# A change to a kernel

A Trainium2 kernel in raw Bass. Each change is traced through the code before it is run; then its result is given, and at the end why.

## The inputs

From the reference program:

~~~python
kernel_name = 'mk_gnn_ffn_d1_gnn_r8_7a94a8'
_drawn_inputs = setup_inputs
def setup_inputs(seed: int=0):
    np.random.seed(seed)
    _w = jnp.asarray
    def _rec_inputs():
        import jax
        import jax.numpy as jnp
        _gk = jax.random.key(seed)
        x = -0.0003713 + 1 * jax.random.normal(jax.random.fold_in(_gk, 1), (6250, 256), jnp.float32)
        src = jax.random.randint(jax.random.fold_in(_gk, 2), (100000,), 0, 6250, jnp.int32)
        dst = jnp.minimum((6250 * jax.random.uniform(jax.random.fold_in(_gk, 3), (100000,)) ** 2.0).astype(jnp.int32), 49999)
        _o = jnp.argsort(dst, stable=True)
        src = src[_o]
        dst = dst[_o]
        return (x, src, dst)
    x, src, dst = _rec_inputs()
    def _L0_gnn_setup():
        import jax, jax.numpy as jnp
        import numpy as np
        N, E, D_IN, D_OUT = (6250, 200000, 256, 256)
        key = jax.random.key(seed)
        k1, k2, k3, k4, k5, k6 = jax.random.split(key, 6)
        x = jax.random.normal(k1, (N, D_IN), dtype=jnp.float32)
        edge_index = jax.random.randint(k2, (2, E), 0, N, dtype=jnp.int64)
        s = 1.0 / np.sqrt(D_IN)
        W1 = jax.random.uniform(k3, (D_OUT, D_IN), minval=-s, maxval=s, dtype=jnp.float32)
        b1 = jax.random.uniform(k4, (D_OUT,), minval=-s, maxval=s, dtype=jnp.float32)
        W2 = jax.random.uniform(k5, (D_OUT, D_IN), minval=-s, maxval=s, dtype=jnp.float32)
        b2 = jax.random.uniform(k6, (D_OUT,), minval=-s, maxval=s, dtype=jnp.float32)
        return {'x': x, 'W1': W1, 'b1': b1, 'W2': W2, 'b2': b2, 'edge_index': edge_index}
    _L0_gnn_all = _L0_gnn_setup()
    _L0_gnn_in = {k: v for k, v in _L0_gnn_all.items() if k in ('W1', 'b1', 'W2', 'b2')}
    del _L0_gnn_all
    def _L0_ffn_setup():
        import jax, jax.numpy as jnp
        import numpy as np
        B, S, D, H, E, K = (8, 1024, 256, 1024, 8, 2)
        key = jax.random.key(seed)
        ks = jax.random.split(key, 7)
        s_in = 1.0 / np.sqrt(D)
        s_hid = 1.0 / np.sqrt(H)
        return {'x': jax.random.normal(ks[0], (B, S, D), dtype=jnp.float32), 'Wg': jax.random.uniform(ks[1], (E, D), jnp.float32, -s_in, s_in), 'bg': jax.random.uniform(ks[2], (E,), jnp.float32, -s_in, s_in), 'W1': jax.random.uniform(ks[3], (E, H, D), jnp.float32, -s_in, s_in), 'b1': jax.random.uniform(ks[4], (E, H), jnp.float32, -s_in, s_in), 'W2': jax.random.uniform(ks[5], (E, D, H), jnp.float32, -s_hid, s_hid), 'b2': jax.random.uniform(ks[6], (E, D), jnp.float32, -s_hid, s_hid)}
    _L0_ffn_all = _L0_ffn_setup()
    _L0_ffn_in = {k: v for k, v in _L0_ffn_all.items() if k in ('Wg', 'bg', 'W1', 'b1', 'W2', 'b2')}
    del _L0_ffn_all
    return {'x': x, 'src': src, 'dst': dst, 'L0_gnn_W1': _L0_gnn_in['W1'], 'L0_gnn_b1': _L0_gnn_in['b1'], 'L0_gnn_W2': _L0_gnn_in['W2'], 'L0_gnn_b2': _L0_gnn_in['b2'], 'L0_ffn_Wg': _L0_ffn_in['Wg'], 'L0_ffn_bg': _L0_ffn_in['bg'], 'L0_ffn_W1': _L0_ffn_in['W1'], 'L0_ffn_b1': _L0_ffn_in['b1'], 'L0_ffn_W2': _L0_ffn_in['W2'], 'L0_ffn_b2': _L0_ffn_in['b2']}
def setup_inputs(seed=0):
    import zlib
    import numpy as np
    out = dict(_drawn_inputs(seed))
    spreads = {}
    factors = {'L0_ffn_b1': 6.405, 'L0_ffn_b2': 5.036}
    for name, (base, spread) in spreads.items():
        noise = np.random.default_rng([zlib.crc32(name.encode()), seed]).standard_normal(out[name].shape)
        drawn = base * np.exp(spread * noise) if base else spread * noise
        out[name] = jnp.asarray(drawn.astype(out[name].dtype))
    for name, factor in factors.items():
        out[name] = (out[name] * factor).astype(out[name].dtype)
    return out
~~~

## The kernel

This version passes the check below. Parts that the changes do not touch are left out, as marked.

~~~python
from contextlib import ExitStack
import concourse.bass as bass
from concourse import mybir
ALU = mybir.AluOpType
ACT = mybir.ActivationFunctionType
AX = mybir.AxisListType
F32 = mybir.dt.float32
F16 = mybir.dt.float16
I32 = mybir.dt.int32
ENG = mybir.EngineType
P = 128
N = 6250
D = 256
DK = D // P
H = 1024
HB = H // P
E = 8
K = 2
EDGES = 100000
NT = -(-N // P)
TAIL = N - (NT - 1) * P
U = 7
NB = NT // U
NP = NT * P
W = D + 1
EPS = 1e-5
EP = 125
EC = EDGES // EP
COLS = [128, 176, 240, 256]
NG = len(COLS)
COL0 = [sum(COLS[:g]) for g in range(NG + 1)]
HALVES = 2
UNIT = HALVES * P
UNITS = [-(-EP * c // UNIT) for c in COLS]
UNIT0 = [sum(UNITS[:g]) for g in range(NG + 1)]
CH = [HALVES * u for u in UNITS]
SEGS = [-(-(u + NT - 1) // 8) * 8 for u in UNITS]
SEG0 = [sum(SEGS[:g]) for g in range(NG + 1)]
RUN = SEGS[0:NG - 1] + [UNITS[NG - 1] + NT - 1]
ALL = SEG0[NG - 1] + RUN[NG - 1]
CHMAX, UMAX, SMAX = max(CH), max(UNITS), max(SEGS)
COUNTS = 1023
assert SEG0[NG] <= COUNTS
RU = 8
BACK = 4
WIDE = 16
BW = NT + 1
TH = WIDE // 2 * BW
RT = [c // WIDE for c in COLS]
RT0 = [sum(RT[:g]) for g in range(NG + 1)]
OH0 = [2 * a for a in RT0]
PC = 8
BY_ACT = 4
FIRST_PLACED = (33, 50)
PT = [c // PC for c in COLS]
PT0 = [sum(PT[:g]) for g in range(NG + 1)]
OHB = 3
QUAD = 4
SEG_BANKS = (0, 1, 2, 3, 6, 7)
NPS = len(SEG_BANKS)
YB = 12
AHEAD = 10
BY_DVE = 4
LAG = 2
FAR = 4
PB = 3
def parts_of(span):
    a, b = 8 * span // 100, 42 * span // 100
    return (0, a), a + LAG + 1, (a + LAG + 2, b), b + LAG + 1, (b + LAG + 2, span - FAR + LAG)
COUNT, START, RANK, WHERE, PLACE = zip(*(parts_of(n - 16) for n in SEGS[0:NG - 1]))
TABLE = [(r[1] + 6, r[1] + 10, r[1] + 14, n - 15, n - 11, n - 7) for r, n in zip(RANK, SEGS)]
SELF = (4, 118)
PAIRS = -(-NT // 2)
STEPS = 2 * PAIRS + 4
def blocks_of(p):
    return range(2 * p, min(2 * p + 2, NT))
def added_in(t):
    return 2 * (t // 2) + 5
FIRST = UNITS[NG - 1] - 3
DRAIN = FIRST + NT + 18
TINY = 1e-30
assert SELF[1] + 4 <= FIRST
UE = U * E
CHUNK = [0, 14, 35, 42, 49]
NCH = len(CHUNK) - 1
LATE = 35
TC = 7
RX = 3
NA = 10
RING3 = SEG0[NG - 1] + FIRST
RANKED = 32
LATE_BESIDE = {0: range(35, 37), 1: range(37, 42), 2: range(42, 47), 3: range(47, 49)}
TAKEN = (3, 8)
def bank_of(n):
    return SEG_BANKS[n % NPS] if n < RING3 else (n - RING3) % 3
def free_after(n):
    return n - NPS + 1 if n < RING3 else max(RING3, n - 3 + 1)
NOWHERE = 1 << 20
T = 128
TT = T // P
def most_blocks(n, buckets, size):
    return (n + buckets * (size - 1)) // size
TILES = most_blocks(K * N, E, T)
TILES += TILES % 2
SLOTS = TILES * T
SC = SLOTS // P
COLS_E = K * NT
TX = -(-COLS_E // TC)
FB = CHUNK[1]
COLS_A = K * FB
TA = COLS_A // TC
SB = SC - NA
assert NA * T + E * (T - 1) <= COLS_A * P and COLS_A % TC == 0 and NA % 2 == 0 and TT == 1
def scaled_before(g, c):
    return PT0[g] * PC + c - (PC - BY_ACT) * PT[0] if g else c // PC * BY_ACT + c % PC
class Count:
    def __init__(self):
        self.k = 0
    def value(self):
        return self.k
    def up(self):
        self.k += 1
        return self.k
def share(window, total, k):
    a, b = window
    if not a <= k < b:
        return range(0)
    return range(total * (k - a) // (b - a), total * (k - a + 1) // (b - a))
def gnn_moe(nc, x, xt, src, dst, gw1t, gw2t, gb1, gb2, wgt, bg, w1, b1, w2, b2, out):
    ytab = nc.dram_tensor("ytab", [NP, D], F32, kind="Internal").ap()
    xtab = nc.dram_tensor("xtab", [NP + 1, D], F32, kind="Internal").ap()
    ptab = nc.dram_tensor("ptab", [K * NP, 1], F32, kind="Internal").ap()
    xtab_a = nc.dram_tensor("xtab_a", [FB * P + 1, D], F32, kind="Internal").ap()
    ptab_a = nc.dram_tensor("ptab_a", [COLS_A * P, 1], F32, kind="Internal").ap()
    with ExitStack() as ctx:
        def sb(name, shape, dt=F32):
            return ctx.enter_context(nc.sbuf_tensor(name, shape, dt))
        def sem(name):
            return ctx.enter_context(nc.semaphore(name))
        bank = [ctx.enter_context(nc.psum_tensor(f"bank{i}", [P, 512], F32)) for i in range(8)]
# ... lines 141 to 144 left out
        before = sb("before", [P, P])
# ... lines 146 to 168 left out
        ROOM = 23100
# ... lines 170 to 177 left out
        def take16(n):
            return take(-(-n // 2), F16)[:, 0:n]
# ... lines 180 to 235 left out
        XT = 4
# ... lines 237 to 285 left out
        FREED = -(-a // W)
        FREED_X = -(-(a + 2 * TT * D) // W)
        G = range(NG)
# ... lines 289 to 335 left out
        def row_of(t):
            return node[:, t, :]
        def tile_x(j):
            return (j * TC, 0, NA) if j < TA else ((j - TA) * TC, NA, SC)
        def hidden_bank(j, m):
            return bank[1 + (j * HB + m) % 3] if isinstance(j, int) and j < NA else bank[1 + m % 4]
        def out_bank(j, b):
            return bank[7] if isinstance(j, int) and j < NA else bank[5 + b]
        def loaded(eng, table, a, n, top_value):
            _, at = nc.values_load_multi_w_load_instructions(
                table[0:1, a:a + n], engines=[eng], min_val=0, max_val=top_value,
                skip_runtime_bounds_check_because="the table's own making bounds it")
            return at
# ... lines 349 to 353 left out
            def store_y(j):
                n = min(4, NT - 4 * j)
                sp.wait_ge(s_y, 4 * j + n)
                b = j % 3
                sp.dma_start(y_v[:, 4 * j:4 * j + n, :], ybuf[:, 4 * b:4 * b + n, :]).then_inc(s_yst[b], 16)
# ... lines 359 to 398 left out
            def stored_late(blocks):
                for t in blocks:
                    sp.wait_ge(s_xn2, t + 1)
                    sp.dma_start(xt_v[t], xn[:, t % U, :]).then_inc(s_xst[t % U], 16)
# ... lines 403 to 443 left out
            def count_up(tile, pattern, start=0, down_lanes=0):
                pool.iota(tile, pattern=pattern, base=start, channel_multiplier=down_lanes,
                          allow_small_or_imprecise_dtypes=True).then_inc(s_const, 1)
# ... lines 447 to 461 left out
            def triangle(tile, of, op, a, down_lanes):
                pool.affine_select(out=tile, in_=of, compare_op=op, fill=0.0, base=0,
                                   pattern=[[a, P]], channel_multiplier=down_lanes).then_inc(s_const, 1)
# ... lines 465 to 469 left out
            def means(i):
                at = slice(i * U, (i + 1) * U)
                pool.wait_ge(s_sumx, i + 1)
                pool.tensor_scalar(less_mean[:, at], total[:, at], -1.0 / D, None, ALU.mult).then_inc(s_lm, 1)
            def cleared(i):
                at = slice(i * U, (i + 1) * U)
                pool.wait_ge(s_mm, min((i + 1) * U + 1, NT))
                pool.memset(agg3[:, at, 0:D], 0.0).then_inc(s_clear, 1)
                pool.memset(agg3[:, at, D:W], TINY).then_inc(s_clear, 1)
# ... lines 479 to 557 left out
        def _(act):
            act.wait_ge(s_const, 5)
            def mean(t):
                if t % U == 0:
                    act.wait_ge(s_x[t // U], 16 if t // U < NB - 1 else 32)
                act.activation(junk[U + t % U], row_of(t), ACT.Copy, scale=-1.0 / D, accum_out=less_mean[:, t:t + 1]).then_inc(s_lma, 1)
# ... lines 564 to 569 left out
            def roots(i):
                act.wait_ge(s_sqx, (i + 1) * U)
                at = slice(i * U, (i + 1) * U)
                act.activation(std[:, at], square[:, at], ACT.Sqrt, bias=eps[:, 0:1], scale=1.0 / D).then_inc(s_std, 1)
# ... lines 574 to 597 left out
            for t in range(NT + 1):
                if t + AHEAD < NT:
                    spread(t + AHEAD)
                if t < NT:
                    keep_y(t)
                for c in share(FIRST_PLACED, COLS[0], t + 1):
                    if c % PC < BY_ACT:
                        scaled_column(0, c)
            def lanes_widened(q):
                act.wait_ge(s_oh16, q + 1)
                if q >= 2:
                    act.wait_ge(s_agg, QUAD * (q - 1))
                act.activation(onehot[q % 2].rearrange("p k h m -> p (k h) m"), onehot16[q % 2], ACT.Copy).then_inc(s_oh, 1)
            def turned_in(p):
                if p >= 2:
                    act.wait_ge(s_mm1, p - 1)
                first = 2 * p * P
                n = min(2 * P, N - first)
                act.dma_start(turned2[:, p % 2, :, 0:n], xt_cols[:, :, first:first + n]).then_inc(s_xT1[p % 2], 16)
            def moment(t):
                act.wait_ge(s_h, t + 1)
                act.activation(less_mean[:, t:t + 1], total[:, t:t + 1], ACT.Copy, scale=-1.0 / D).then_inc(s_nm2, 1)
            def spread_h(t):
                act.wait_ge(s_nm2, t + 1)
                if t >= 2:
                    act.wait_ge(s_sq2, t - 1)
                act.activation(junk2[:, t % 2], row_of(t), ACT.Square, bias=less_mean[:, t:t + 1], accum_out=square[:, t:t + 1]).then_inc(s_sq2, 1)
            def roots_h(i):
                act.wait_ge(s_sq2, (i + 1) * U)
                at = slice(i * U, (i + 1) * U)
                act.activation(std[:, at], square[:, at], ACT.Sqrt, bias=eps[:, 0:1], scale=1.0 / D).then_inc(s_std2, 1)
            def turn_h(t):
                act.wait_ge(s_tr2, t + 1)
                if t >= XT:
                    act.wait_ge(s_gate, t - XT + 1)
                act.activation(turned[:, t % XT, :], bank[4 + t % 2][:, 0:D], ACT.Copy).then_inc(s_xT2, 1)
            def normed(t):
                i, u = t // U, t % U
                act.wait_ge(s_rs2, i + 1)
                if i > 0:
                    act.wait_ge(s_xst[u], 16 * i)
                    act.wait_ge(s_xa[u], 16 * min(i, FB // U))
                act.activation(xn[:, u, :], row_of(t), ACT.Identity, bias=less_mean_scaled[:, t:t + 1], scale=rstd[:, t:t + 1]).then_inc(s_xn2, 1)
            def stored(t):
                act.wait_ge(s_xn2, t + 1)
                if t < FB:
                    act.dma_start(xa_v[t], xn[:, t % U, :]).then_inc(s_xa[t % U], 16)
                act.dma_start(xt_v[t], xn[:, t % U, :]).then_inc(s_xst[t % U], 16)
            def kept(i):
                a = i * U * P
                full = U if i < NB - 1 else U - 1
                act.wait_ge(s_h, (i + 1) * U)
                act.dma_start(out[a:a + full * P, :].rearrange("(u p) d -> p u d", p=P), node[:, i * U:i * U + full, :]).then_inc(s_out, 16)
                if i == NB - 1:
                    act.dma_start(out[(NT - 1) * P:N, :], node[0:TAIL, NT - 1, :]).then_inc(s_out, 16)
            def tail(r):
                i, u = divmod(r - 12, U)
                if u == 0 and 0 <= i < NB:
                    kept(i)
                if 0 <= r - 5 < NT:
                    moment(r - 5)
                if 0 <= r - 6 < NT:
                    turn_h(r - 6)
                    spread_h(r - 6)
                    if (r - 6) % U == U - 1:
                        roots_h((r - 6) // U)
                if 0 <= r - 16 < LATE:
                    normed(r - 16)
                if 0 <= r - 17 < LATE:
                    stored(r - 17)
                if r == RANKED + 1:
                    act.wait_ge(s_dif, 1)
                    act.activation(ex[:, 0:FB], top[:, 1, 0:FB], ACT.Exp).then_inc(s_exp, 1)
                if r == RANKED + 6:
                    act.wait_ge(s_pT, 1)
                    act.activation(prob_rows[0:COLS_A, :], bank[3][0:COLS_A, 0:P], ACT.Copy).then_inc(s_prow, 1)
                if r == RANKED + 7:
                    act.wait_ge(s_prow, 1)
                    act.dma_start(ptab_a.rearrange("(c p) a -> c (p a)", p=P), prob_rows[0:COLS_A, :]).then_inc(s_ptab, 16)
                if 0 <= r - RANKED - 11 < TA:
                    token_rows(r - RANKED - 11)
                if r == RANKED + 17:
                    act.wait_ge(s_gidx, 1)
                    gstaging(0, 0, False)
                    gstaging(1, 1, False)
                if r == RANKED + 18:
                    act.wait_ge(s_route, 1)
                    pstaging(0, 0, None)
                    pstaging(1, 1, None)
            def token_rows(j):
                act.wait_ge(s_qx, j + 1)
                if j >= RX:
                    act.wait_ge(s_px, j - RX + 1)
                act.activation(ohqv[j % RX][:, 0:TC], ohqx[j % RX][:, 0:TC], ACT.Copy, scale=part[:, 2:3]).then_inc(s_qv, 1)
            def gstaging(j, b, wait):
                if wait:
                    act.wait_ge(s_ft, j - 1)
                act.activation(gstage[:, b], gidx[:, bass.ds(j * TT, TT)], ACT.Copy).then_inc(s_gst, 1)
            def pstaging(j, b, half):
                if half is not None:
                    act.wait_ge(s_pg[b], 16 * TT * half)
                act.activation(pstage[:, b], pidx[:, bass.ds(j * TT, TT)], ACT.Copy).then_inc(s_pst, 1)
            lanes_widened(0)
            for g in G:
                for k in range(RUN[g]):
                    q = (SEG0[g] + k) // QUAD + 1
                    if k % QUAD == 0 and q < SEG0[NG] // QUAD:
                        lanes_widened(q)
                    if g < 3:
                        for c in share(PLACE[g], COLS[g + 1], k):
                            scaled_column(g + 1, c)
                    else:
                        for t in share(SELF, STEPS, k - LAG):
                            if t % 2 == 1 and t // 2 < PAIRS:
                                turned_in(t // 2)
                        tail(k - FIRST)
            def relu(j, b, half):
                act.wait_ge(s_w1[b], (half + 1) * 32)
                for m in range(HB):
                    act.wait_ge(s_fh, j * HB + m + 1)
                    if not (isinstance(j, int) and j == 0) and m == 0:
                        act.wait_ge(s_fy, j)
                    act.activation(hT[:, m, :], hidden_bank(j, m)[:, 0:T], ACT.Relu, bias=b1b[:, b, m:m + 1]).then_inc(s_fr, 1)
            def sstaging(j, b, half):
                if half is not None:
                    act.wait_ge(s_sc2[b], half * 16 * TT)
                act.activation(sstage[:, b], oidx[:, bass.ds(j * TT, TT)], ACT.Copy).then_inc(s_sst, 1)
# ... lines 725 to 727 left out
            for j in range(NA):
# ... lines 729 to 751 left out
                for t in LATE_BESIDE.get(j, range(0)):
                    normed(t)
                for m in share(TAKEN, TX, j):
                    token_rows(TA + m)
            with act.Fori(NA // 2, TILES // 2 - 2) as i:
# ... lines 757 to 769 left out
        def _(pe):
            pe.wait_ge(s_const, 15)
            def count_tile(s, t):
                j = OH0[s] + t
                pe.wait_ge(s_oho, j + 1)
                tile = oh[j % OHB]
                pe.matmul(rank_a[0:1, 0:TH], ones16[0:EP, 0:1], tile[0:EP, 0:TH], start=(t == 0), stop=(t == RT[s] - 1), skip_group_check=True)
                mm = pe.matmul(rank_b[0:1, 0:TH], ones16[0:EP, 0:1], tile[0:EP, TH:2 * TH], start=(t == 0), stop=(t == RT[s] - 1), skip_group_check=True)
                mm.then_inc(s_ohf, 1)
            def rank_part(s, t):
                last = t == RT[s]
                if t == 0:
                    pe.wait_ge(s_s0, s + 1)
                    for k, b in enumerate((1, 2, 0)):
                        pe.matmul(rank_a[0:NT, TH + k:TH + k + 1], s0[0:1, 1 + b:1 + b + NT], ones[0:1, 0:1], start=True, stop=True, skip_group_check=True)
                    pe.matmul(rank_a[0:EP, 0:TH], ones[0:1, 0:EP], s0[0:1, 2:2 + TH], start=True, stop=False, skip_group_check=True)
                    pe.matmul(rank_b[0:EP, 0:TH], ones[0:1, 0:EP], s0[0:1, 2 + TH:2 + 2 * TH], start=True, stop=False, skip_group_check=True)
                j = OH0[s] + RT[s] + t
                if not last:
                    pe.wait_ge(s_oho, j + 1)
                for half, (b, s_done, s_got) in enumerate(((rank_a, s_ta, s_ma), (rank_b, s_tb, s_mb))):
                    at = slice(half * TH, (half + 1) * TH)
                    if t > 0:
                        pe.wait_ge(s_got, RT0[s] + t)
                        mm = pe.matmul(b[0:EP, 0:TH], rem16[0:EP, 0:EP], oh[(j - 1) % OHB][0:EP, at], start=False, stop=last, skip_group_check=True)
                        if half == 1:
                            mm.then_inc(s_ohf, 1)
                    if not last:
                        pe.matmul(b[0:EP, 0:TH], tri16[0:EP, 0:EP], oh[j % OHB][0:EP, at], start=False, stop=False, skip_group_check=True).then_inc(s_done, 1)
            def place_ends(start, g):
                mm = pe.matmul(placed[:, :], zeros[0:EP, 0:P], iota_c[0:EP, :], start=start, stop=not start, skip_group_check=True)
                if not start:
                    mm.then_inc(s_ple, 1)
            def place(g, c):
                j, u = PT0[g] + c // PC, c % PC
                if c == 0:
                    if g > 0:
                        pe.wait_ge(s_tab, g)
                    place_ends(True, g)
                if u == 0:
                    pe.wait_ge(s_c, j + 1)
                    pe.wait_ge(s_vd, j + 1)
                if g > 0 or u < BY_ACT:
                    pe.wait_ge(s_va, scaled_before(g, c) + 1)
                for v in range(2):
                    mm = pe.matmul(placed[:, v * 256:v * 256 + CH[g]], val[j % PB][0:EP, u, v, :], ohc[j % PB][0:EP, u, 0:CH[g]],
                                   start=False, stop=False, skip_group_check=True)
                if u == PC - 1:
                    mm.then_inc(s_pt, 1)
                if c == COLS[g] - 1:
                    place_ends(False, g)
            def segment_blocks(s):
                pe.wait_ge(s_ge, s + 1)
                if s > 0:
                    pe.wait_ge(s_tab, s)
                pe.matmul(misc[:, 0:SEGS[s]], ones[0:NT, :], ge_seg[0:NT, 0:SEGS[s]], start=True, stop=True, skip_group_check=True)
                pe.matmul(misc[:, SMAX:SMAX + UNITS[s]], ones[0:NT, :], ge_unit[0:NT, 0:UNITS[s]], start=True, stop=True, skip_group_check=True).then_inc(s_e1, 1)
            def segment_bounds(s):
                pe.wait_ge(s_unit, s + 1)
                pe.matmul(misc[:, 0:SEGS[s]], step_b[0:NT, :], ge_seg[0:NT, 0:SEGS[s]], start=True, stop=True, skip_group_check=True)
                pe.matmul(misc[:, SMAX:SMAX + SEGS[s]], own_b[0:NT, :], ge_seg[0:NT, 0:SEGS[s]], start=True, stop=True, skip_group_check=True).then_inc(s_e3, 1)
            def lanes_turned(s):
                pe.wait_ge(s_lane, s + 1)
                pe.wait_ge(s_low, s + 1)
                for h in range(HALVES):
                    mm = pe.transpose(misc[0:UNITS[s], h * P:(h + 1) * P], lane1.rearrange("p (u h) -> p u h", h=HALVES)[:, 0:UNITS[s], h], ident[:, :])
                mm.then_inc(s_e6, 1)
            def lanes_picked(s):
                pe.wait_ge(s_laneT, s + 1)
                for h in range(HALVES):
                    mm = pe.matmul(misc[:, h * SMAX:h * SMAX + SEGS[s]], laneT[0:UNITS[s], h, :], picked[0:UNITS[s], 0:SEGS[s]], start=True, stop=True, skip_group_check=True)
                mm.then_inc(s_e8, 1)
            def y_part(t):
                i, u = divmod(t, U)
                if t == 0:
                    pe.wait_ge(s_w2c, 1)
                if u == 0:
                    pe.wait_ge(s_xt[i], 16)
                if t >= 4:
                    pe.wait_ge(s_y, t - 3)
                for k in range(DK):
                    mm = pe.matmul(bank[t % 4][:, 0:D], xT[:, i, k, u * P:(u + 1) * P], gw[:, 1, k, :],
                                   start=(k == 0), stop=(k == DK - 1))
                mm.then_inc(s_mm, 1)
            pe.wait_ge(s_w2t, 16)
            for k in range(DK):
                mm = pe.matmul(bank[3][:, 0:D], ones[:, :], gw[:, 1, k, :], start=(k == 0), stop=(k == DK - 1))
            mm.then_inc(s_w2s, 1)
            for t in range(RT[0]):
                count_tile(0, t)
            for t in range(NT + 1):
                if t < NT:
                    y_part(t)
                for r in share((8, 32), RT[0] + 1, t):
                    rank_part(0, r)
                if t == 33:
                    segment_blocks(0)
                if t == 36:
                    segment_bounds(0)
                for c in share(FIRST_PLACED, COLS[0], t):
                    place(0, c)
            lanes_turned(0)
            lanes_picked(0)
            pe.wait_ge(s_ones, 1)
            pe.wait_ge(s_y, NT)
            def self_part(t):
                if t % 2 == 0 and t >= 4:
                    p = t // 2 - 2
                    if p == 0:
                        pe.wait_ge(s_w1c, 2)
                    pe.wait_ge(s_xT1[p % 2], 16 * (p // 2 + 1))
                    if p >= 2:
                        pe.wait_ge(s_add1, 2 * (p - 1))
                    for u, n in enumerate(blocks_of(p)):
                        for k in range(DK):
                            mm = pe.matmul(bank[4 + p % 2][:, u * D:(u + 1) * D], turned2[:, p % 2, k, u * P:(u + 1) * P], gw[:, 0, k, :],
                                           start=(k == 0), stop=(k == DK - 1))
                    mm.then_inc(s_mm1, 1)
            def weight_sums():
                pe.wait_ge(s_w, 16 * 7)
                for k in range(DK):
                    pe.matmul(bank[5][:, 0:D], ones[:, :], gw[:, 0, k, :], start=(k == 0), stop=(k == DK - 1))
                for k in range(DK):
                    mm = pe.matmul(bank[5][:, D:D + E], ones[:, :], gate_w[:, k, :], start=(k == 0), stop=(k == DK - 1))
                mm.then_inc(s_w1s, 1)
            def turned_h(t):
                pe.wait_ge(s_h, t + 1)
                if t < 2:
                    pe.wait_ge(s_add1, NT)
                else:
                    pe.wait_ge(s_xT2, t - 1)
                for k in range(DK):
                    mm = pe.transpose(bank[4 + t % 2][:, k * P:(k + 1) * P], row_of(t)[:, k * P:(k + 1) * P], ident[:, :])
                mm.then_inc(s_tr2, 1)
            def gates(t):
                i, u = t // U, t % U
                pe.wait_ge(s_xT2, t + 1)
                if u == 0:
                    if i < 2:
                        pe.wait_ge(s_sum, RING3)
                    else:
                        pe.wait_ge(s_gadd, i - 1)
                for k in range(DK):
                    mm = pe.matmul(bank[6 + i % 2][:, u * E:(u + 1) * E], turned[:, t % XT, k * P:(k + 1) * P], gate_w[:, k, :],
                                   start=(k == 0), stop=(k == DK - 1))
                mm.then_inc(s_gate, 1)
            def tail(r):
                if 0 <= r - 3 < NT:
                    turned_h(r - 3)
                if 0 <= r - 5 < NT:
                    gates(r - 5)
                if r == RANKED - 1:
                    pe.wait_ge(s_const, 17)
                    pe.wait_ge(s_tot, 1)
                    pe.matmul(bank[3][:, 0:E], ones[:, :], tot[:, 0, :], start=True, stop=True)
                    pe.matmul(bank[3][:, E:2 * E], before[:, :], tot[:, 0, :], start=True, stop=True).then_inc(s_sums, 1)
                if r == RANKED + 2:
                    pe.wait_ge(s_prob, 1)
                    pe.wait_ge(s_kept, 1)
                    pe.transpose(bank[3][0:COLS_A, 0:P], prob_a.rearrange("p k t -> p (k t)"), ident[:, :]).then_inc(s_pT, 1)
                if r == RANKED + 10:
                    pe.wait_ge(s_prow, 1)
                    token_ends(True, bank[3], NA)
                if 0 <= r - RANKED - 10 < TA:
                    token_columns(r - RANKED - 10, bank[3])
                if r == RANKED + 10 + TA - 1:
                    token_ends(False, bank[3], NA)
            def token_ends(start, b, n):
                mm = pe.matmul(b[:, 0:n], zeros[:, 0:P], iota_c[:, 0:n], start=start, stop=not start, skip_group_check=True)
                if not start:
                    mm.then_inc(s_pl, 1)
            def token_columns(j, b):
                c, low, high = tile_x(j)
                pe.wait_ge(s_qv, j + 1)
                pe.wait_ge(s_cv, j + 1)
                for u in range(TC):
                    pe.matmul(b[:, 0:high - low], ohqv[j % RX][:, u, :], ohcx[j % RX][:, u, 0:high - low], start=False, stop=False, skip_group_check=True)
                    mm = pe.matmul(b[:, 0:high - low], ohqx[j % RX][:, u, :], ohcv[j % RX][:, u, 0:high - low], start=False, stop=False, skip_group_check=True)
                mm.then_inc(s_px, 1)
            def beside(g, k):
                if g < 3:
                    s = g + 1
                    for t in share(COUNT[g], RT[s], k):
                        count_tile(s, t)
                    for t in share(RANK[g], RT[s] + 1, k):
                        rank_part(s, t)
                    if k == TABLE[g][0]:
                        segment_blocks(s)
                    if k == TABLE[g][1]:
                        segment_bounds(s)
                    if k == TABLE[g][3]:
                        lanes_turned(s)
                    if k == TABLE[g][4]:
                        lanes_picked(s)
                else:
                    if k == 0:
                        weight_sums()
                    for t in share(SELF, STEPS, k):
                        self_part(t)
                    tail(k - FIRST)
            def placed_beside(g, k):
                if g < 3:
                    for c in share(PLACE[g], COLS[g + 1], k):
                        place(g + 1, c)
            for g in G:
                for k in range(RUN[g]):
                    n = SEG0[g] + k
                    if k == 0:
                        pe.wait_ge(s_tab, g + 1)
                        pe.sem_inc(s_pass)
                    if k % 16 == 0:
# ... lines 981 to 1000 left out
            def totals_of_all():
                pe.wait_ge(s_tot, NCH)
                pe.matmul(bank[4][:, 0:E], ones[:, :], below[:, NCH, :], start=True, stop=True)
                pe.matmul(bank[5][:, 0:NCH * E], before[:, :], tot.rearrange("p i e -> p (i e)"), start=True, stop=False)
                pe.matmul(bank[5][:, 0:NCH * E], ones[:, :], below[:, 0:NCH, :].rearrange("p i e -> p (i e)"), start=False, stop=True).then_inc(s_sums, 1)
# ... lines 1006 to 1043 left out
            for j in range(NA):
                hidden(j, j % 2, j // 2)
                turn(j + 1, 1 - j % 2, (j + 1) // 2, False)
                output(j, j % 2, j // 2, j == 0)
                if j == 0:
                    tail(52)
                    tail(53)
                if j == 1:
                    totals_of_all()
                if j == 3:
                    pe.wait_ge(s_prob, 2)
                    pe.transpose(bank[4][0:COLS_E, 0:P], prob.rearrange("p k t -> p (k t)"), ident[:, :]).then_inc(s_pT, 1)
                if j == TAKEN[0]:
                    pe.wait_ge(s_gadd, NB)
                    token_ends(True, bank[6], SB)
                for m in share(TAKEN, TX, j):
                    token_columns(TA + m, bank[6])
                if j == TAKEN[1] - 1:
                    token_ends(False, bank[6], SB)
            with pe.Fori(NA // 2, TILES // 2 - 1) as i:
                for b in range(2):
                    hidden(i * 2 + b, b, i)
                    turn(i * 2 + b + 1, 1 - b, i + b, False)
                    output(i * 2 + b, b, i, False)
            i = TILES // 2 - 1
            hidden(2 * i, 0, i)
            turn(2 * i + 1, 1, i, False)
            output(2 * i, 0, i, False)
            hidden(2 * i + 1, 1, i)
            output(2 * i + 1, 1, i, False)
        @block.vector
        def _(v):
            n_v = Count()
            def step(ins):
                ins.then_inc(s_v, 1)
                v.wait_ge(s_v, n_v.up())
            def begun(ins):
                ins.then_inc(s_v, 1)
                n_v.up()
            def settle():
                v.wait_ge(s_v, n_v.value())
            def pairs(a, u, n):
                return a.rearrange("p (u a) r -> p u a r", a=1).to_broadcast([EP, u, n // 2, 2])
            def counted(u, n):
                return iota_c[0:EP, 0:n].rearrange("p (u a r) -> p u a r", u=1, r=2).to_broadcast([EP, u, n // 2, 2])
            def in_pairs(a):
                return a.rearrange("p u (a r) -> p u a r", r=2)
            def block_onehots(s, t, again):
                j = OH0[s] + (RT[s] if again else 0) + t
                c = COL0[s] + t * WIDE
                if j >= OHB:
                    v.wait_ge(s_ohf, j - OHB + 1)
                v.tensor_tensor(in_pairs(oh[j % OHB][0:EP, :].rearrange("p (u b) -> p u b", b=BW)), counted(WIDE, BW),
                                pairs(blk2[0:EP, c:c + WIDE, :], WIDE, BW), ALU.is_equal).then_inc(s_oho, 1)
            def starts(s):
                v.wait_ge(s_ohf, OH0[s] + RT[s])
                settle()
                for half, b in enumerate((rank_a, rank_b)):
                    begun(v.tensor_copy(prod[0:1, :].rearrange("p (b u) -> p u b", u=WIDE)[:, half * 8:half * 8 + 8, :],
                                        b[0:1, 0:TH].rearrange("p (u b) -> p u b", b=BW)))
                settle()
                step(v.tensor_tensor_scan(excl[0:1, :], prod0[0:1, 1:1 + 2 * TH], zeros[0:1, 0:1].to_broadcast([1, 2 * TH]), 0.0, ALU.add, ALU.add))
                step(v.tensor_copy(s0[0:1, 2:2 + 2 * TH].rearrange("p (u b) -> p b u", b=BW), excl[0:1, :].rearrange("p (b u) -> p b u", u=WIDE)))
                v.sem_inc(s_s0)
                block_onehots(s, 0, True)
            def rank_slot(s, t):
                if t > 0:
                    picked_ranks(s, t - 1)
                if t + 1 < RT[s]:
                    block_onehots(s, t + 1, True)
            def picked_ranks(s, t):
                j = OH0[s] + RT[s] + t
                k = RT0[s] + t + 1
                settle()
                v.wait_ge(s_ta, k)
                if t == 0:
                    v.tensor_copy(c3[s % 2][0:NT, :], rank_a[0:NT, TH:TH + 3]).then_inc(s_c3, 1)
                v.tensor_tensor(prod[0:EP, 0:TH], rank_a[0:EP, 0:TH], oh[j % OHB][0:EP, 0:TH], ALU.mult).then_inc(s_ma, 1)
                v.wait_ge(s_tb, k)
                v.tensor_tensor(prod[0:EP, TH:2 * TH], rank_b[0:EP, 0:TH], oh[j % OHB][0:EP, TH:2 * TH], ALU.mult).then_inc(s_mb, 1)
                v.wait_ge(s_ma, k)
                v.wait_ge(s_mb, k)
                v.tensor_reduce(pos[0:EP, t * WIDE:(t + 1) * WIDE], prod[0:EP, :].rearrange("p (u b) -> p u b", b=BW), AX.X, ALU.add).then_inc(s_v, 1)
                n_v.up()
            def positions(s):
                C = COLS[s]
                settle()
                v.wait_ge(s_q, PT0[s])
                v.wait_ge(s_c, PT0[s])
                pi, pt = pos_i[0:EP, 0:C], pos_t[0:EP, 0:C]
                def doubled(k):
                    return v.tensor_copy(pos_cq[0:EP, k, 0:C, :], pt.rearrange("p (c r) -> p c r", r=1).to_broadcast([EP, C, 2]))
                step(v.tensor_copy(pi, pos[0:EP, 0:C]))
                step(v.tensor_scalar(pt, pi, 7, None, ALU.logical_shift_right))
                step(doubled(0))
                step(v.tensor_scalar(pt, pi, P - 1, None, ALU.bitwise_and))
                step(doubled(1))
            def place_tile(s, i):
                j, c = PT0[s] + i, i * PC
                if j >= PB:
                    v.wait_ge(s_pt, j - PB + 1)
                if j % PB == 2:
                    v.wait_ge(s_ohf, OH0[s + 1])
                v.tensor_tensor(in_pairs(ohq[j % PB][0:EP]), counted(PC, P), pairs(pos_cq[0:EP, 1, c:c + PC, :], PC, P), ALU.is_equal).then_inc(s_q, 1)
                v.tensor_tensor(in_pairs(ohc[j % PB][0:EP, :, 0:CH[s]]), counted(PC, CH[s]), pairs(pos_cq[0:EP, 0, c:c + PC, :], PC, CH[s]),
                                ALU.is_equal).then_inc(s_c, 1)
                v.wait_ge(s_q, j + 1)
                if s == 0:
                    m = PC - BY_ACT
                    v.tensor_tensor(in_pairs(val[j % PB][0:EP, BY_ACT:PC, 0, :]), in_pairs(ohq[j % PB][0:EP, BY_ACT:PC]),
                                    pairs(val1_2[0:EP, c + BY_ACT:c + PC, :], m, P), ALU.mult)
                c += COL0[s]
                v.tensor_tensor(in_pairs(val[j % PB][0:EP, :, 1, :]), in_pairs(ohq[j % PB][0:EP]), pairs(val2_2[0:EP, c:c + PC, :], PC, P), ALU.mult).then_inc(s_vd, 1)
            def segment_steps(s):
                v.wait_ge(s_c3, s + 1)
                c = c3[s % 2]
                begun(v.tensor_copy(floor_i[0:NT, 0:1], c[0:NT, 0:1]))
                begun(v.tensor_tensor(edge_b[0:NT, 0:1], c[0:NT, 1:2], c[0:NT, 0:1], ALU.subtract))
                step(v.tensor_tensor(edge_b[0:NT, 1:2], c[0:NT, 0:1], c[0:NT, 2:3], ALU.subtract))
                begun(v.tensor_scalar(own_b[0:NT, :], ones[0:NT, :], edge_b[0:NT, 0:1], None, ALU.mult))
                begun(v.tensor_scalar(step_b[0:NT, :], ones[0:NT, :], edge_b[0:NT, 1:2], None, ALU.mult))
# ... lines 1165 to 1185 left out
            def segment_bounds(s):
                n = SEGS[s]
                v.wait_ge(s_e3, s + 1)
                begun(v.scalar_tensor_tensor(out=low[:, 0:n], in0=unit[:, 0:n], scalar=-float(UNIT), in1=misc[:, 0:n], op0=ALU.mult, op1=ALU.add))
                step(v.scalar_tensor_tensor(out=high[:, 0:n], in0=unit[:, 0:n], scalar=-float(UNIT), in1=misc[:, SMAX:SMAX + n], op0=ALU.mult, op1=ALU.add))
                v.sem_inc(s_low)
            def rows_listed(s):
                m = CH[s]
                v.wait_ge(s_ple, s + 1)
                v.wait_ge(s_ohf, OH0[s + 1])
                settle()
                w = [got[k][:, 0:m] for k in range(4)]
                begun(v.tensor_scalar(w[0], placed[:, 0:m], -1.0, None, ALU.add))
                step(v.tensor_copy(w[1], placed[:, 256:256 + m]))
                begun(v.tensor_scalar(w[2], w[1], 7, None, ALU.logical_shift_right))
                step(v.tensor_scalar(w[3], w[1], P - 1, None, ALU.bitwise_and))
                begun(v.tensor_scalar(lane1[:, 0:m], w[3], 1.0, None, ALU.add))
                step(v.scalar_tensor_tensor(out=w[1], in0=w[0], scalar=8.0, in1=w[2], op0=ALU.mult, op1=ALU.add))
                v.sem_inc(s_lane)
                step(v.tensor_scalar(rowidx[s % 2][:, 0:m], w[1], 0.0, None, ALU.max))
                v.sem_inc(s_rowtab)
            def lanes_kept(s):
                v.wait_ge(s_e6, s + 1)
                v.tensor_copy(laneT[0:UNITS[s]].rearrange("p h q -> p (h q)"), misc[0:UNITS[s], 0:HALVES * P]).then_inc(s_laneT, 1)
            def lanes_of(s):
                n = SEGS[s]
                v.wait_ge(s_e8, s + 1)
                at = [lane_of[:, 0:n, h] for h in range(HALVES)]
                def doubled(a):
                    return a.rearrange("p (k r) -> p k r", r=1).to_broadcast([P, n, 2])
                for h in range(HALVES):
                    begun(v.scalar_tensor_tensor(out=at[h], in0=low[:, 0:n], scalar=part[:, h:h + 1], in1=misc[:, h * SMAX:h * SMAX + n],
                                                 op0=ALU.is_le, op1=ALU.mult))
                settle()
                for h in range(HALVES):
                    begun(v.scalar_tensor_tensor(out=lane2[s % 2][:, 0:n, h, :], in0=doubled(high[:, 0:n]), scalar=part[:, h:h + 1],
                                                 in1=doubled(at[h]), op0=ALU.is_gt, op1=ALU.mult))
                settle()
                v.sem_inc(s_tab)
            def sums(i):
                v.wait_ge(s_x[i], 16 if i < NB - 1 else 32)
                at = slice(i * U, (i + 1) * U)
                v.tensor_reduce(total[:, at], node[:, at, :], AX.X, ALU.add).then_inc(s_sumx, 1)
            def reciprocals(i):
                v.wait_ge(s_std, i + 1)
                v.reciprocal(rstd[:, i * U:(i + 1) * U], std[:, i * U:(i + 1) * U]).then_inc(s_rstd, 1)
            s_, d_, t_ = src_i[0:EP, :], dst_i[0:EP, :], tmp_i[0:EP, :]
            def twice(a, at):
                return a[:, at].rearrange("p (c r) -> p c r", r=1).to_broadcast([EP, at.stop - at.start, 2])
            first, rest = slice(0, COLS[0]), slice(COLS[0], EC)
            v.wait_ge(s_src, 16)
            v.wait_ge(s_const, 15)
            step(v.tensor_scalar(t_, s_, 7, None, ALU.logical_shift_right))
            step(v.tensor_copy(blk2[0:EP, first, :], twice(t_, first)))
            for t in range(3):
                block_onehots(0, t, False)
            sums(0)
            v.wait_ge(s_w2s, 1)
            v.scalar_tensor_tensor(out=gw[:, 1], in0=bank[3][:, 0:D].rearrange("p (a n) -> p a n", a=1).to_broadcast([P, DK, D]),
                                   scalar=-1.0 / D, in1=gw[:, 1], op0=ALU.mult, op1=ALU.add).then_inc(s_w2c, 1)
            for t in range(3, RT[0]):
                block_onehots(0, t, False)
            sums(1)
            starts(0)
            reciprocals(0)
            sums(2)
            step(v.tensor_copy(blk2[0:EP, rest, :], twice(t_, rest)))
            step(v.tensor_scalar(t_, s_, P - 1, None, ALU.bitwise_and))
            v.wait_ge(s_dst, 16)
            step(v.tensor_scalar(s_, d_, 7, 7, ALU.bitwise_and, ALU.logical_shift_left))
            step(v.tensor_tensor(val2_2[0:EP], twice(t_, slice(0, EC)), twice(s_, slice(0, EC)), ALU.add))
            sums(3)
            reciprocals(1)
            for t in range(RT[0] + 1):
                rank_slot(0, t)
                if t == 0:
                    step(v.tensor_scalar(t_, d_, 3, None, ALU.logical_shift_right))
                    step(v.tensor_scalar(val1[0:EP, :], t_, 1.0, None, ALU.add))
                    begun(v.tensor_copy(val1_2[0:EP], twice(val1[0:EP, :], first)))
                if t in (2, 4, 7):
                    reciprocals(2 + (2, 4, 7).index(t))
            positions(0)
            segment_steps(0)
            settle()
            reciprocals(5)
            for i in range(PT[0]):
                place_tile(0, i)
                if i == 1:
                    segment_units(0)
                if i == 6:
                    reciprocals(6)
                if i == 5:
                    segment_bounds(0)
            rows_listed(0)
            lanes_kept(0)
            lanes_of(0)
            v.wait_ge(s_w, 16 * 7)
            begun(v.tensor_tensor(gb[:, 0], gb[:, 0], gb[:, 1], ALU.add))
            def lane_onehots(q):
                g = max(g for g in G if SEG0[g] <= q * QUAD)
                k = q * QUAD - SEG0[g]
                if q >= 2:
                    v.wait_ge(s_oh, q - 1)
                m = QUAD * HALVES
                v.tensor_tensor(onehot16[q % 2].rearrange("p k (m r) -> p k m r", r=2),
                                lanes16[:, :].rearrange("p (a m r) -> p a m r", a=1, r=2).to_broadcast([P, m, P // 2, 2]),
                                lane2[g % 2][:, k:k + QUAD].rearrange("p k h (a r) -> p (k h) a r", a=1).to_broadcast([P, m, P // 2, 2]),
                                ALU.is_equal).then_inc(s_oh16, 1)
            def centred_weights():
                v.wait_ge(s_w1s, 1)
                v.scalar_tensor_tensor(out=gw[:, 0], in0=bank[5][:, 0:D].rearrange("p (a n) -> p a n", a=1).to_broadcast([P, DK, D]),
                                       scalar=-1.0 / D, in1=gw[:, 0], op0=ALU.mult, op1=ALU.add).then_inc(s_w1c, 1)
                v.scalar_tensor_tensor(out=gate_w[:, :, :], in0=bank[5][:, D:D + E].rearrange("p (a n) -> p a n", a=1).to_broadcast([P, DK, E]),
                                       scalar=-1.0 / D, in1=gate_w[:, :, :], op0=ALU.mult, op1=ALU.add).then_inc(s_w1c, 1)
            def self_steps(t):
                if t % 2 == 1 and t >= 5:
                    p = (t - 5) // 2
                    v.wait_ge(s_mm1, p + 1)
                    for u, m in enumerate(blocks_of(p)):
                        v.scalar_tensor_tensor(out=row_of(m), in0=bank[4 + p % 2][:, u * D:(u + 1) * D], scalar=rstd[:, m:m + 1], in1=row_of(m),
                                               op0=ALU.mult, op1=ALU.add).then_inc(s_add1, 1)
            def biased(i):
                v.wait_ge(s_add1, (i + 1) * U)
                a = node[:, i * U:(i + 1) * U, :]
                v.tensor_tensor(a, a, gb[:, 0:1, :].to_broadcast([P, U, D]), ALU.add).then_inc(s_bias, 1)
# ... lines 1311 to 1317 left out
            def inverse(t):
                if t == 0:
                    v.wait_ge(s_bias, NB)
                v.wait_ge(s_sum, SEG0[NG - 1] + UNITS[NG - 1] + t)
                begun(v.reciprocal(rcnt[:, t:t + 1], agg3[:, t, D:W]))
            def h_row(t):
                v.scalar_tensor_tensor(out=row_of(t), in0=agg3[:, t, 0:D], scalar=rcnt[:, t:t + 1], in1=row_of(t),
                                       op0=ALU.mult, op1=ALU.add, accum_out=total[:, t:t + 1]).then_inc(s_h, 1)
            def spread_out(i):
                at = slice(i * U, (i + 1) * U)
                v.wait_ge(s_std2, i + 1)
                step(v.reciprocal(rstd[:, at], std[:, at]))
                v.tensor_tensor(less_mean_scaled[:, at], less_mean[:, at], rstd[:, at], ALU.mult).then_inc(s_rs2, 1)
            def each_expert(a, n):
                return a.rearrange("p (n a) -> p n a", a=1).to_broadcast([P, n, E])
            def each_node(a, n):
                return a.rearrange("p (a e) -> p a e", a=1).to_broadcast([P, n, E])
# ... lines 1335 to 1341 left out
            def chunk(c):
                return slice(CHUNK[c], CHUNK[c + 1]), CHUNK[c + 1] - CHUNK[c]
            def by_expert(a, c):
                return a[:, CHUNK[c] * E:CHUNK[c + 1] * E].rearrange("p (e n) -> p e n", e=E)
            def highest(c, k):
                at, n = chunk(c)
                step(v.tensor_reduce(top[:, k, at], score[:, at], AX.X, ALU.max))
            def ties(c, k):
                at, n = chunk(c)
                step(v.tensor_tensor(prodx[:, at], score[:, at], each_expert(top[:, k, at], n), ALU.is_equal))
                step(v.tensor_tensor(prodx[:, at], prodx[:, at], each_node(down[:, :], n), ALU.mult))
            def first_of_ties(c, k):
                at, n = chunk(c)
                step(v.tensor_reduce(chosen[:, at], prodx[:, at], AX.X, ALU.max))
                step(v.tensor_tensor(sel[k][:, at], each_node(down[:, :], n), each_expert(chosen[:, at], n), ALU.is_equal))
            def others(c):
                at, n = chunk(c)
                step(v.scalar_tensor_tensor(out=score[:, at], in0=sel[0][:, at], scalar=-3e38, in1=score[:, at], op0=ALU.mult, op1=ALU.add))
# ... lines 1360 to 1369 left out
            def scanned(c):
                at = slice(CHUNK[c] * E, CHUNK[c + 1] * E)
                begun(v.tensor_tensor_scan(incl_of[:, at], fresh_of[:, at], both_of[:, at], 0.0, ALU.mult, ALU.add))
# ... lines 1373 to 1385 left out
            def two_of(a, n):
                return a.rearrange("p (c r) -> p c r", r=1).to_broadcast([P, n, 2])
# ... lines 1388 to 1393 left out
                def spread(a, m):
                    return a[:, c:c + TC, :].rearrange("p u (a r) -> p u a r", a=1).to_broadcast([P, TC, m // 2, 2])
                def steps(a, b):
                    return iota_c[:, a:b].rearrange("p (u a r) -> p u a r", u=1, r=2).to_broadcast([P, TC, (b - a) // 2, 2])
# ... lines 1398 to 1401 left out
            def tile_experts(a, b, ge, ge_n):
                step(v.tensor_tensor(ge[0:1, 0:b - a], iota[0:1, a:b].rearrange("p (j a) -> p j a", a=1).to_broadcast([1, b - a, E]),
                                     tiles_to[0:1, :].rearrange("p (a e) -> p a e", a=1).to_broadcast([1, b - a, E]), ALU.is_ge))
                step(v.tensor_reduce(ge_n[0:1, 0:b - a], ge[0:1, 0:b - a], AX.X, ALU.add))
                v.tensor_scalar(texp[0:1, a:b], ge_n[0:1, 0:b - a], -1.0, None, ALU.add).then_inc(s_texp, 1)
# ... lines 1407 to 1463 left out
            def tail(r):
                settle()
                if 0 <= r - 3 < NT:
                    inverse(r - 3)
                for at, do in enumerate((spread_out, scores)):
                    i, u = divmod(r - 14 - at, U)
                    if u == 0 and 0 <= i < NB:
                        do(i)
                for c in range(NCH):
                    choices(c, r - 9 - CHUNK[c + 1])
                if 0 <= r - 3 < NT:
                    settle()
                    h_row(r - 3)
                first_tiles(r - RANKED)
            def tile_of(window, s, k):
                return [c // PC for c in share(window, COLS[s], k) if c % PC == 0]
            def beside(g, k):
                if g < 3:
                    s = g + 1
                    for t in share(COUNT[g], RT[s], k):
                        block_onehots(s, t, False)
                    if k == START[g]:
                        starts(s)
                    for t in share(RANK[g], RT[s] + 1, k):
                        rank_slot(s, t)
                    if k == WHERE[g]:
# ... lines 1490 to 1495 left out
                else:
                    if k == LAG + 1:
                        centred_weights()
                    if k == LAG + 2:
                        routing_constants()
                    for t in share(SELF, STEPS, k):
                        self_steps(t)
                    for i in range(NB):
# ... lines 1504 to 1588 left out
            for j in range(2, NA):
                if j == 2:
                    totals_read()
                for m in share(TAKEN, TX, j):
                    token_tile(TA + m)
                    if m == 0:
# ... lines 1595 to 1613 left out
def kernel(**inputs):
# ... lines 1615 to 1630 left out
    args = [nc.dram_tensor(f"in_{k}", v.shape, mybir.dt.from_np(v.dtype), kind="ExternalInput").ap() for k, v in arrays.items()]
    o = nc.dram_tensor("out_0", (N, D), F32, kind="ExternalOutput").ap()
# ... lines 1633 to 1636 left out
~~~

## The check

Each version is built for the chip and then run in the instruction-level simulator with its race detector on. The run must end, and the outputs must be finite and agree with the reference within bounds. A version can fail by a data race, a semaphore race, a deadlock, NaN or inf, wrong values, a read of memory that it has not written, or a refusal by the build. The simulator fills memory that was never written with NaN and refuses most reads of bytes that still belong to an earlier tile. The race detector takes semaphore waits and drains, with what follows from them, as order. Queue order serves between TensorE's matmuls and transposes, except in the row-tile case below; on another engine it does not order a compute instruction's write after an earlier compute instruction's read, whatever the distance. It also counts as data races, when nothing orders them, two engines on one PSUM bank and 32-partition quadrant, reads included; two matmuls from different row tiles of one tiling mode into one bank and quadrant; and two Pool instructions in which different Q7 cores both read or both write the same 16 partitions, the cores being counted from each operand's start partition. A wait on an engine's compute instruction covers its earlier compute instructions. Most reads of SBUF or PSUM bytes last written under another tensor's name are refused, padding included.

## Change 1, to the kernel above

~~~diff
--- before.py
+++ after.py
@@ -51,7 +51,7 @@
 OH0 = [2 * a for a in RT0]
 PC = 8
 BY_ACT = 4
-FIRST_PLACED = (33, 50)
+FIRST_PLACED = (36, 50)
 PT = [c // PC for c in COLS]
 PT0 = [sum(PT[:g]) for g in range(NG + 1)]
 OHB = 3
@@ -656,8 +656,9 @@
                     kept(i)
                 if 0 <= r - 5 < NT:
                     moment(r - 5)
+                if 0 <= r - 7 < NT:
+                    turn_h(r - 7)
                 if 0 <= r - 6 < NT:
-                    turn_h(r - 6)
                     spread_h(r - 6)
                     if (r - 6) % U == U - 1:
                         roots_h((r - 6) // U)
@@ -860,7 +861,7 @@
             for t in range(NT + 1):
                 if t < NT:
                     y_part(t)
-                for r in share((8, 32), RT[0] + 1, t):
+                for r in share((8, 26), RT[0] + 1, t):
                     rank_part(0, r)
                 if t == 33:
                     segment_blocks(0)
@@ -914,10 +915,10 @@
                                    start=(k == 0), stop=(k == DK - 1))
                 mm.then_inc(s_gate, 1)
             def tail(r):
-                if 0 <= r - 3 < NT:
-                    turned_h(r - 3)
-                if 0 <= r - 5 < NT:
-                    gates(r - 5)
+                if 0 <= r - 4 < NT:
+                    turned_h(r - 4)
+                if 0 <= r - 6 < NT:
+                    gates(r - 6)
                 if r == RANKED - 1:
                     pe.wait_ge(s_const, 17)
                     pe.wait_ge(s_tot, 1)
@@ -1101,6 +1102,8 @@
                 for half, b in enumerate((rank_a, rank_b)):
                     begun(v.tensor_copy(prod[0:1, :].rearrange("p (b u) -> p u b", u=WIDE)[:, half * 8:half * 8 + 8, :],
                                         b[0:1, 0:TH].rearrange("p (u b) -> p u b", b=BW)))
+                if s == 0:
+                    reciprocals(0)
                 settle()
                 step(v.tensor_tensor_scan(excl[0:1, :], prod0[0:1, 1:1 + 2 * TH], zeros[0:1, 0:1].to_broadcast([1, 2 * TH]), 0.0, ALU.add, ALU.add))
                 step(v.tensor_copy(s0[0:1, 2:2 + 2 * TH].rearrange("p (u b) -> p b u", b=BW), excl[0:1, :].rearrange("p (b u) -> p b u", u=WIDE)))
@@ -1247,7 +1250,6 @@
                 block_onehots(0, t, False)
             sums(1)
             starts(0)
-            reciprocals(0)
             sums(2)
             step(v.tensor_copy(blk2[0:EP, rest, :], twice(t_, rest)))
             step(v.tensor_scalar(t_, s_, P - 1, None, ALU.bitwise_and))
~~~

### Trace

1. The diff, hunk by hunk.
 - `FIRST_PLACED` goes from (33, 50) to (36, 50). This touches group 0 placement on TensorE (`placed`, `s_pt`) and on ScalarE (`scaled_column`, `s_va`).
 - ScalarE `tail`: `turn_h(r - 6)` becomes `turn_h(r - 7)`. It reads `bank[4 + t % 2]`, writes `turned`, and increments `s_xT2`.
 - TensorE rank window: (8, 32) becomes (8, 26). It touches `rank_a`, `rank_b`, `s_ta`, `s_tb`, `s_ohf`.
 - TensorE `tail`: `turned_h` moves from r-3 to r-4 and `gates` from r-5 to r-6 (`s_tr2`, `s_gate`, banks 4 to 7).
 - VectorE `starts`: `reciprocals(0)` now runs inside, when s == 0.
 - VectorE main: the old `reciprocals(0)` after `starts(0)` is removed.

2. Constants. N = 6250 gives NT = 49, U = 7, NB = 7. COLS = [128, 176, 240, 256]. RT[0] = 8, PT[0] = 16. UNITS[3] = 125*256/256 = 125. RUN[3] = 125 + 48 = 173. FIRST = 122. COLS_A = 28 and TA = 4.

3. Placement window. Can TensorE at t = 36 block on `segment_bounds(0)` with nothing placed? It waits for `s_unit` >= 1. VectorE reaches `segment_units(0)` after `place_tile(0, 1)`. Tiles 0 and 1 have j < PB, so neither takes the `s_pt` wait. `segment_blocks(0)` has run at t = 33. `segment_units` is left out, but nothing printed in front of it needs a placed tile. `place_tile(0, 3)` waits for `s_pt` >= 1, which comes from `place` at t = 36 and later. VectorE's `segment_bounds(0)` at i = 5 needs `s_e3`, issued at t = 36 before `place`.

4. ScalarE columns. `share(FIRST_PLACED, COLS[0], t + 1)` covers trips 35 to 48, all 128 columns. Trip 41 reaches column 63, in tile 7. Tile 7 comes after `reciprocals(6)`, which needs `roots(6)`. That needs squares through row block 48, and `spread(48)` is issued at trip 38. Tile 6 is first needed at trip 40. The later window therefore asks no more of VectorE at any trip than the old one, where trip 38 already reached tile 6.

5. Is `placed` still free when `place_ends(True, 0)` starts? For g = 0 it has no wait of its own. `segment_blocks(0)` at t = 33 waits for `s_ge` >= 1 on the same queue ahead of it, both before and after the change. So this ordering is kept.

6. Rank window. share((8, 26), 9, t) gives part r at t = 9 + 2r: part 0 at 9, part 7 at 23, part 8 at 25. Part 0 waits for `s_s0`, which now follows `reciprocals(0)`, so it also needs `s_std` >= 1. In the old code `sums(2)` came after `reciprocals(0)`, and block 14, the first of chunk 2, is spread at ScalarE trip 4. TensorE blocks only at t = 9, after nine or more `y_part` calls. No cycle shows there.

7. Does part 8 at t = 25 close a cycle through `reciprocals(4)`? It waits for `s_ma` >= 8, from `picked_ranks(0, 7)` in `rank_slot(0, 8)`, after `reciprocals(4)`. That needs squares through block 34, and `spread(34)` is in ScalarE trip 24. Trip 24 has behind it only `keep_y(23)`, and TensorE has issued `y_part(25)` before part 8. Even a root issued two trips later would be reachable. The place of the `roots` call is in left-out lines, so a longer lag cannot be checked. Nothing printed shows a cycle.

8. `reciprocals(0)` sits between two copies into `prod` and a `settle()`. It reads `std[:, 0:7]` and writes `rstd[:, 0:7]`, disjoint from `prod`, and waits for `s_std` itself. Its neighbours still settle through `s_v`. The name is defined before `starts(0)` is called.

9. Tail in steady state. TensorE at r issues `turned_h(r-4)`, waiting for `s_h` >= r-3 and `s_xT2` >= r-5, the latter from `turn_h(r-6)`, which ScalarE issues at r-1. Then `gates(r-6)` waits for `s_xT2` >= r-5, the same copy. `turn_h(r-7)` waits for `s_tr2` >= r-6, from TensorE at r-3, and for `s_gate` >= r-10, from `gates(r-11)`. The steady part is consistent, and banks 4 and 5 keep their semaphore pairs.

10. Tail at its end. How far does r run on TensorE? `beside` is called over k in range(RUN[3]), so k reaches at most 172 and r at most 172 - 122 = 50. The printed expert loop adds, under `if j == 0:`, `tail(52)` and `tail(53)`. The call for r = 51 is not in the printed lines.

11. Old code: r = 51 gave `turned_h(48)` and `gates(46)`, r = 52 gave `gates(47)`, and r = 53 gave `gates(48)`. With t running 0 to 48, that was the last piece of TensorE tail work, so the calls ended exactly where the work ended.

12. New code: r = 52 gives `turned_h(48)` and `gates(46)`, and r = 53 gives `gates(47)`. `gates(48)` needs r = 54. The diff adds no call with 54. In the passing code `tail(54)` would do nothing on TensorE: r-3 and r-5 give 51 and 49, both out of range, and no RANKED branch matches (the last is 32 + 10 + 4 - 1 = 45). A hidden loop covering 52 to 54 would have issued `gates(47)` and `gates(48)` twice beside the printed calls. No call for 54 is therefore to be expected.

13. What depends on the missing matmul? `gates` increments `s_gate` once per block, so it ends at 48, not 49. Chunk 6 is blocks 42 to 48, in bank 6. Columns 6*E to 7*E of that bank are never computed for block 48. `scores(6)` is left out, but it consumes a whole chunk of seven and is the source of the seventh `s_gadd`. The printed TensorE line at j == 3 is `pe.wait_ge(s_gadd, NB)`, with NB = 7. With the last gate absent, a wait in `scores(6)` for 49 gates is never met, `s_gadd` stays at 6, and TensorE stops there. Routing of the last chunk stops too, so `s_prob` >= 2, also awaited at j == 3, cannot come.

14. ScalarE has the same edge: `turn_h(48)` now needs r = 55. The old last tail work there was r = 54 (`turn_h(48)`, `spread_h(48)`, `roots_h(6)`, `kept(6)`). Its closing calls are left out, so whether it too loses its last trip stays open. The TensorE loss does not depend on it.

15. Weighing. The windows and the moved reciprocal raise no printed fault. The dropped `gates(48)` is present on every schedule. If `scores(6)` did not wait for the full count, stale columns would give wrong values instead, but a per-chunk count wait is by far the likelier form. The forecast is a hang in the last gate chunk, with `s_gate` at 48 and `s_gadd` at 6.

Verdict before the run: it deadlocks (chance of passing: 4 in 100).

### Result

The version deadlocked.

~~~text
DeadlockException: Deadlock detected!
simulate(): machine quiescent with 21 timeline(s) still parked — deadlock:
  The program has branches, so an instruction said to be still to come may never run.
  Core 0: DVE is stuck at I-33390 (TensorTensor, kernel.py:1340): gates_done (Sem191) is 48 and must be >= 49. Everything found on this core that adds to it has run; PE I-24580 (Matmult, kernel.py:914) is the last in program order.
  Core 0: PE is stuck at I-24630 (Matmult, kernel.py:1004): totals_e (Sem210) is 2 and must be >= 4. DVE I-33405 (EventSemaphore, just before kernel.py:1350) would add 1, but comes 8 instructions after I-33390, where DVE is stuck; 1 more instruction would add to it.
  Core 0: SP is stuck at I-34
~~~

## Trying a fix

Steps 12 and 13 found this. `gates_done` at 48 of 49, with VectorE stuck at kernel.py:1340, is the absent `gates(48)`. TensorE's `totals_e` at 2 of 4 is `totals_of_all` awaiting `s_tot`, earlier than the wait that step 13 named. The SP entry is cut off.

~~~diff
--- before.py
+++ after.py
@@ -78,4 +78,9 @@
     return 2 * (t // 2) + 5
 FIRST = UNITS[NG - 1] - 3
+CAUGHT_UP = RUN[NG - 1] - 1 - FIRST
+def lagged(r, lag):
+    a = r - lag - (1 if r <= CAUGHT_UP else 0)
+    b = r - lag + (1 if r >= CAUGHT_UP else 0)
+    return range(max(a, 0), min(b, NT))
 DRAIN = FIRST + NT + 18
 TINY = 1e-30
@@ -657,6 +662,6 @@
                 if 0 <= r - 5 < NT:
                     moment(r - 5)
-                if 0 <= r - 7 < NT:
-                    turn_h(r - 7)
+                for t in lagged(r, 6):
+                    turn_h(t)
                 if 0 <= r - 6 < NT:
                     spread_h(r - 6)
@@ -916,8 +921,8 @@
                 mm.then_inc(s_gate, 1)
             def tail(r):
-                if 0 <= r - 4 < NT:
-                    turned_h(r - 4)
-                if 0 <= r - 6 < NT:
-                    gates(r - 6)
+                for t in lagged(r, 3):
+                    turned_h(t)
+                for t in lagged(r, 5):
+                    gates(t)
                 if r == RANKED - 1:
                     pe.wait_ge(s_const, 17)
~~~

The longer lag holds through r = 49. At r = 50 each helper issues two blocks, so the calls from 51 issue what the passing kernel issued, ending with `gates(48)` at 53 and `turn_h(48)` at 54. TensorE at 50 needs `turn_h(44)` and `turn_h(45)`, whose own waits are met by TensorE trips up to 49. The remaining risk is another fault in the moved windows or reciprocal, which the hang may have hidden. Chance of passing: 88 in 100.

The patched version passed the check.

The run confirms that the patched counts suffice and that no other fault stops the check; a chip run was not made. The patch cures the fault, since `gates(48)` is issued again. It gives up the longer lag from r = 50 on. `turn_h(48)` at 54 rests on unprinted ScalarE calls, and `turned_h(48)` and `gates(46)` at 51 rest on an unprinted TensorE call. A `tail(54)` beside `tail(53)` could mend TensorE's side. No run tested the ScalarE hunk, the windows or the moved reciprocal alone.

## Why change 1 failed

The deciding rule is that a wait for a count needs increments that add up to it, from instructions that run. It comes from the code and the message. Before the change, `gates(r - 5)` made the last printed call, `tail(53)`, reach the last block exactly.

A chip would be harmed too, since the Trainium skill, in "Debugging Trainium Hangs", lists unsatisfiable semaphore waits as a cause of kernel hangs (not run).

The trace in hindsight. The forecast was right. Steps 10 to 12 decided it.

Step 9 is false in "which ScalarE issues at r-1": with `turn_h(r - 7)`, `turn_h(r-6)` is issued at r+1. Its conclusion survives, since ScalarE at r+1 needs TensorE's work only up to r-2.

Step 13 is false in "TensorE stops there", meaning `pe.wait_ge(s_gadd, NB)` at j == 3. It stopped earlier, at j == 1, on `pe.wait_ge(s_tot, NCH)`.

Step 13 inferred the wait for 49 from left-out `scores`, and step 12 inferred that no call for 54 exists. The message bears out both. Step 7's placing of `roots` rested on left-out lines. So did step 14's doubt about `turn_h(48)`, which stays open for the failing version, because the patched version restores the old trips before the closing calls.

To carry over. When a software-pipelined step is delayed by one trip, recompute the trip of its last item and check that the loop and every hand-written closing call reach it, then compare the total increments with the final wait.
